# A change to a kernel

A Trainium2 kernel in Tile for eight cores. Each change is traced through the code before it is run; then its result is given, and at the end why.

## The inputs

From the reference program:

~~~python
kernel_name = 'mk_recurrent_d1_jaxref_r4_8a3611'
~~~

The reference program's inputs, by name, type and shape, before any split over the cores:

~~~text
L0_attn_x: bfloat16 [1, 4096, 256]
L0_attn_time_decay: bfloat16 [256]
L0_attn_time_first: bfloat16 [256]
L0_attn_time_mix_k: bfloat16 [1, 1, 256]
L0_attn_time_mix_v: bfloat16 [1, 1, 256]
L0_attn_time_mix_r: bfloat16 [1, 1, 256]
L0_attn_Wk: bfloat16 [256, 256]
L0_attn_Wv: bfloat16 [256, 256]
L0_attn_Wr: bfloat16 [256, 256]
L0_attn_Wo: bfloat16 [256, 256]
L0_ffn_cn_w1: bfloat16 [256, 256]
L0_ffn_cn_b1: bfloat16 [256]
L0_ffn_cn_w2: bfloat16 [256, 128]
L0_ffn_cn_b2: bfloat16 [128]
L0_ffn_cn_w3: bfloat16 [128, 64]
L0_ffn_cn_b3: bfloat16 [64]
L0_ffn_cn_w4: bfloat16 [64, 1]
L0_ffn_cn_b4: bfloat16 [1]
L0_ffn_gc_w1: bfloat16 [256, 128]
L0_ffn_gc_b1: bfloat16 [128]
L0_ffn_gc_w2: bfloat16 [128, 64]
L0_ffn_gc_b2: bfloat16 [64]
L0_ffn_gc_w3: bfloat16 [64, 1]
L0_ffn_gc_b3: bfloat16 [1]
L0_ffn_adaptive_range: bfloat16 [1]
~~~

## The kernel

This version passes the check below.

~~~python
import numpy as np
import ml_dtypes
from concourse import mybir
import concourse.bass as bass
from concourse.masks import make_identity
from concourse.libnrt import PhysicalAddress, get_dma_mask_from_physical, logical_to_physical_core_id
A = mybir.AluOpType
F = mybir.ActivationFunctionType
AX = mybir.AxisListType.X
f32 = mybir.dt.float32
bf = mybir.dt.bfloat16
LNEXP_SET = "natural_log_exp_and_others"
GELU_SET = "gelu_and_others"
EXP_SET = "exp_and_others"
def input_shard_spec():
    return {"L0_attn_x": (None, ("core_a", "core_b", "hbm"), None)}
def _rank_table():
    t = np.zeros((8, 128, 32), np.float32)
    for r in range(8):
        e = np.zeros((8, 2), np.float32)
        if r:
            e[r - 1] = 1.0
        t[r, :, 0:16] = e.reshape(-1)
        for j in range(8):
            t[r, :, 16 + j] = 512.0 * (r - 1 - j) if j < r else 0.0
            t[r, :, 24 + j] = 0.0 if j < r else 1e38
    return t
def _ramp_rows():
    n = 511 - np.arange(512)
    r = np.zeros((4, 512), np.float32)
    r[0::2] = 256 * (n // 256)
    r[1::2] = n % 256
    return r
def kernel(tc, ins, outs):
    nc = tc.nc
    with nc.allow_low_precision(reason="bf16 intermediates of a bf16 kernel"), tc.manual_schedule():
        _body(tc, nc, ins, outs[0])
def _body(tc, nc, ins, out):
    V, S, T, G, Y = nc.vector, nc.scalar, nc.tensor, nc.gpsimd, nc.sync
    I = {k.replace("L0_attn_", "").replace("L0_ffn_", ""): v[(slice(None),) * len(v.shape)] for k, v in ins.items()}
    RG = [list(range(8))]
    with tc.sbuf_pool(name="s", bufs=1) as P, \
            tc.psum_pool(name="pk", bufs=2) as PK, \
            tc.psum_pool(name="pr", bufs=1) as PR, \
            tc.psum_pool(name="ph", bufs=1) as PH, \
            tc.psum_pool(name="pm", bufs=3) as PM:
        def sb(name, shape, dt=bf):
            return P.tile(shape, dt, name=name)
        def mm(name, shape, dt=f32):
            return PM.tile(shape, dt, name=name, tag="mm")
        dump = PR.tile([128, 128], f32, name="dump", tag="tiny")
        def tiny(name, shape):
            return PR.tile(shape, f32, name=name, tag="tiny")
        def warm(n):
            for _ in range(n):
                T.matmul(dump[:, 0:128], lhsT=ident[:], rhs=ident[:], start=True, stop=True)
        xt = sb("xt", [128, 4, 256])
        xv = I["x"][0].rearrange("(n p) c -> p n c", p=128)
        Y.dma_start(out=xt[:, 2:4], in_=xv[:, 2:4])
        Y.dma_start(out=xt[:, 0:2], in_=xv[:, 0:2])
        W = {}
        def loadw(n):
            W[n] = sb("w_" + n, [128, 2, 256])
            Y.dma_start(out=W[n][:], in_=I[n].rearrange("(c p) d -> p c d", p=128))
        stA = sb("stA", [10, 128])
        stB = sb("stB", [7, 128])
        V.memset(stB[:], 0.0)
        def loadrow(q, t_, row, n):
            a = I[n]
            a = a[0, 0] if len(a.shape) == 3 else a
            q.dma_start(out=t_[row:row + 2, :], in_=a.rearrange("(c p) -> c p", p=128))
        loadrow(Y, stA, 4, "time_mix_k")
        loadw("Wk")
        loadrow(Y, stA, 6, "time_mix_v")
        loadrow(Y, stA, 8, "time_mix_r")
        loadw("Wv")
        loadw("Wr")
        loadw("cn_w1")
        gw1 = sb("gw1", [128, 2, 128])
        Y.dma_start(out=gw1[:], in_=I["gc_w1"].rearrange("(c p) d -> p c d", p=128))
        w2 = sb("w2", [128, 2, 128])
        Y.dma_start(out=w2[:], in_=I["cn_w2"].rearrange("(c p) d -> p c d", p=128))
        w3 = sb("w3", [128, 2, 128])
        V.memset(w3[:], 0.0)
        for h in range(2):
            Y.dma_start(out=w3[:, h, h * 64:h * 64 + 64], in_=I["cn_w3"])
        gw2 = sb("gw2", [128, 64])
        Y.dma_start(out=gw2[:], in_=I["gc_w2"])
        b1r = sb("b1r", [128, 128])
        V.memset(b1r[:], 0.0)
        Y.dma_start(out=b1r[0:2, :], in_=I["cn_b1"].rearrange("(c p) -> c p", p=128))
        brow = sb("brow", [1, 4])
        for n, w, row in (("cn_b2", 128, 0), ("gc_b1", 128, 1), ("cn_b3", 64, 2), ("gc_b2", 64, 3)):
            Y.dma_start(out=stB[row:row + 1, 0:w], in_=I[n].unsqueeze(0))
        Y.dma_start(out=stB[2:3, 64:128], in_=I["cn_b3"].unsqueeze(0))
        for n, row, o in (("cn_w4", 4, 0), ("gc_w3", 5, 0), ("cn_w4", 6, 64)):
            Y.dma_start(out=stB[row:row + 1, o:o + 64], in_=I[n].rearrange("p o -> o p"))
        for i, n in enumerate(("cn_b4", "gc_b3", "adaptive_range")):
            Y.dma_start(out=brow[:, i:i + 1], in_=I[n].unsqueeze(0))
        loadw("Wo")
        S.preload_act_table_set(LNEXP_SET)
        tenth = sb("tenth", [128, 1], f32)
        V.memset(tenth[:], 0.1)
        eps = sb("eps", [128, 1], f32)
        V.memset(eps[:], 1e-5)
        ones = sb("ones", [128, 256])
        V.memset(ones[:], 1.0)
        sgn = sb("sgn", [128, 2], f32)
        V.memset(sgn[0:64, 0:1], -1.0)
        V.memset(sgn[64:128, 0:1], 1.0)
        V.memset(sgn[0:64, 1:2], 1.0)
        V.memset(sgn[64:128, 1:2], -1.0)
        ident = sb("ident", [128, 128])
        make_identity(nc, ident[:])
        warm(30)
        loadrow(G, stA, 0, "time_decay")
        loadrow(G, stA, 2, "time_first")
        pid = G.partition_id()
        tab = sb("tab", [128, 32], f32)
        tdram = nc.inline_tensor(_rank_table(), "rank_table")
        G.dma_start(out=tab[:], in_=tdram[bass.ds(pid, 1)].rearrange("o p k -> (o p) k"))
        rrow = sb("rrow", [128, 512])
        V.memset(rrow[:], 0.0)
        w4r = sb("w4r", [128, 2, 128])
        V.memset(w4r[:], 0.0)
        rdram = nc.inline_tensor(_ramp_rows().astype(ml_dtypes.bfloat16), "ramp_rows")
        G.dma_start(out=rrow[0:4, :], in_=rdram[:, :])
        st = sb("st", [128, 4, 6], f32)
        mv = sb("mv", [128, 4, 2], f32)
        lnv = sb("lnv", [128, 4], f32)
        rstd = sb("rstd", [128, 4], f32)
        xn = sb("xn", [128, 4, 256])
        xT = sb("xT", [128, 2, 514])
        zero = sb("zero", [128, 1], f32)
        V.memset(zero[:], 0.0)
        def stats(h):
            for i in (2 * h, 2 * h + 1):
                V.bn_stats(st[:, i], xt[:, i])
            for i in (2 * h, 2 * h + 1):
                V.bn_aggr(mv[:, i], st[:, i])
            hs = slice(2 * h, 2 * h + 2)
            S.activation(lnv[:, hs], mv[:, hs, 1], F.Ln, bias=eps[:])
            S.activation(rstd[:, hs], lnv[:, hs], F.Exp, scale=-0.5)
        def norm_tile(i):
            V.tensor_scalar(xn[:, i], xt[:, i], mv[:, i, 0:1], rstd[:, i:i + 1], A.subtract, A.mult)
            tp = mm(f"tp{i}", [128, 2, 128], bf)
            for c in range(2):
                T.transpose(tp[:, c], xn[:, i, c * 128:(c + 1) * 128], ident[:])
            return tp
        def evac(i, tp):
            V.tensor_copy(xT[:, :, 2 + i * 128:130 + i * 128], tp[:])
        WA, WB = {}, {}
        col = sb("col", [128, 10], f32)
        om = sb("om", [128, 6], f32)
        def wtrans(n, c, pool=None):
            tp = mm(f"t{n}{c}", [128, 256], bf) if pool is None else PH.tile([128, 256], bf, name=f"t{n}{c}", tag=pool)
            for d in range(2):
                T.transpose(tp[:, d * 128:(d + 1) * 128], W[n][:, d, c * 128:(c + 1) * 128], ident[:])
            return tp
        def wevac(q, n, c, tp):
            if c == 0:
                WA[n] = sb("A" + n, [128, 2, 256])
                WB[n] = sb("B" + n, [128, 2, 256])
            S.activation(WA[n][:, c], tp[:], F.Copy, scale=col[:, 4 + 2 * q + c:5 + 2 * q + c])
            S.activation(WB[n][:, c], tp[:], F.Copy, scale=om[:, 2 * q + c:2 * q + c + 1])
        mine1 = sb("mine1", [128, 2], f32)
        stats(1)
        V.bn_stats(st[:, 0], xt[:, 0])
        V.bn_stats(st[:, 1], xt[:, 1])
        colp = mm("colp", [128, 10])
        T.matmul(colp[:], lhsT=stA[:], rhs=ident[0:10, 0:10], start=True, stop=True)
        S.activation(col[:], colp[:], F.Copy)
        S.activation(om[:], colp[:, 4:10], F.Copy, scale=-1.0, bias=1.0)
        t3 = norm_tile(3)
        t2 = norm_tile(2)
        V.bn_aggr(mv[:, 0], st[:, 0])
        V.bn_aggr(mv[:, 1], st[:, 1])
        S.activation(lnv[:, 0:2], mv[:, 0:2, 1], F.Ln, bias=eps[:])
        S.activation(rstd[:, 0:2], lnv[:, 0:2], F.Exp, scale=-0.5)
        V.tensor_copy(mine1[:], t3[:, :, 127])
        ev1 = sb("ev1", [128, 8, 2], f32)
        with tc.collective(replica_groups=RG, shared_outs=[ev1[:]], sems=1) as cc:
            inc = cc.remote_dma_broadcast_einops(ev1[:], mine1[:], remote_sem=cc.sems[0], repeat="R p f -> S p R f")
            cc.wait_inc(cc.sems[0], inc, acquire=[ev1[:]])
        wk0 = wtrans("Wk", 0, "h10")
        wk1 = wtrans("Wk", 1, "h11")
        evac(3, t3)
        ew0 = sb("ew0", [128, 2], f32)
        S.activation(ew0[:], col[:, 0:2], F.Exp)
        wevac(0, "Wk", 0, wk0)
        t1 = norm_tile(1)
        evac(2, t2)
        t0 = norm_tile(0)
        evac(1, t1)
        wevac(0, "Wk", 1, wk1)
        evac(0, t0)
        wn0 = sb("wn0", [128, 2], f32)
        G.tensor_scalar(wn0[:], ew0[:], -1.0, None, A.mult)
        w4c = sb("w4c", [128, 2, 4])
        wb = wn0[:].unsqueeze(2).to_broadcast([128, 2, 2])
        G.tensor_copy(w4c[:, :, 0:2], wb)
        G.tensor_tensor(w4c[:, :, 2:4], wb, w4c[:, :, 0:2], A.subtract)
        w4p = mm("w4p", [4, 2, 128], bf)
        wn = sb("wn", [128, 2], f32)
        G.tensor_tensor(wn[:], w4c[:, :, 0], w4c[:, :, 2], A.add)
        smp = tiny("smp", [128, 2])
        for c in range(2):
            for i in range(4):
                T.matmul(smp[:, c:c + 1], lhsT=xn[:, i, c * 128:(c + 1) * 128], rhs=ones[:, 0:1], start=(i == 0), stop=(i == 3))
        wv0 = wtrans("Wv", 0, "h10")
        for c in range(2):
            T.transpose(w4p[:, c], w4c[:, c], ident[:])
        S.activation(w4r[0:4], w4p[:], F.Copy)
        wevac(1, "Wv", 0, wv0)
        wv1 = wtrans("Wv", 1, "h11")
        wevac(1, "Wv", 1, wv1)
        for c in range(2):
            wevac(2, "Wr", c, wtrans("Wr", c))
        ind = sb("ind", [128, 512])
        G.memset(ind[:], 0.0)
        G.memset(ind[0:2, :], 1.0)
        G.affine_select(out=ind[0:2, :], in_=ind[0:2, :], compare_op=A.is_ge, fill=0.0, base=0, pattern=[[1, 512]], channel_multiplier=-256)
        G.affine_select(out=ind[0:2, :], in_=ind[0:2, :], compare_op=A.is_ge, fill=0.0, base=255, pattern=[[-1, 512]], channel_multiplier=256)
        k = [PK.tile([128, 512], f32, name=f"k{c}", tag="k") for c in range(2)]
        def proj(dst, n, c, ramp=False):
            cs_ = slice(c * 128, (c + 1) * 128)
            for i in range(2):
                T.matmul(dst, lhsT=WA[n][:, i, cs_], rhs=xT[:, i, 2:514], start=(i == 0), stop=False, skip_group_check=True)
            for i in range(2):
                T.matmul(dst, lhsT=WB[n][:, i, cs_], rhs=xT[:, i, 1:513], start=False, stop=(i == 1 and not ramp), skip_group_check=True)
            if ramp:
                T.matmul(dst, lhsT=w4r[:, c], rhs=rrow[:], start=False, stop=True, skip_group_check=True)
        pr1 = sb("pr1", [128, 8, 2], f32)
        V.tensor_tensor(pr1[:], ev1[:], tab[:, 0:16].rearrange("p (j f) -> p j f", j=8), A.mult)
        V.tensor_reduce(xT[:, :, 1], pr1[:].rearrange("p j f -> p f j"), AX, A.add)
        proj(k[0][:], "Wk", 0, ramp=True)
        proj(k[1][:], "Wk", 1, ramp=True)
        w1 = W["cn_w1"]
        w1t = sb("w1t", [128, 2, 256])
        V.tensor_scalar(w1t[:, 0], w1[:, 1], sgn[:, 0:1], None, A.mult)
        V.tensor_scalar(w1t[:, 1], w1[:, 0], sgn[:, 1:2], None, A.mult)
        X1 = sb("X1", [128, 4, 256])
        X2 = sb("X2", [128, 4, 256])
        def xpair(dst, wm, h):
            xp = mm(f"xp{h}", [128, 2, 256])
            for j in range(2):
                i = 2 * h + j
                for c in range(2):
                    T.matmul(xp[:, j], lhsT=xT[:, c, 2 + i * 128:130 + i * 128], rhs=wm[:, c], start=(c == 0), stop=(c == 1))
            return xp
        M = sb("M", [128, 2, 513], f32)
        mine2 = sb("mine2", [128, 8], f32)
        mx1 = sb("mx1", [128, 1], f32)
        we = sb("we", [128, 2, 512])
        v = sb("v", [128, 2, 512])
        junk = sb("junk", [128, 512])
        V.memset(M[:, :, 0], -1e38)
        ew = sb("ew", [128, 2], f32)
        V.tensor_scalar(ew[:], wn[:], -1.0, None, A.mult)
        sgb = sb("sgb", [128, 2], f32)
        V.tensor_tensor(sgb[:], wn[:], col[:, 2:4], A.add)
        V.tensor_scalar(sgb[:], sgb[:], -0.5, None, A.mult)
        WD = sb("WD", [128, 2, 8], f32)
        for c in range(2):
            V.scalar_tensor_tensor(WD[:, c], tab[:, 16:24], ew[:, c:c + 1], tab[:, 24:32], A.mult, A.add)
        V.tensor_copy(mine2[:, 6:8], smp[:])
        def mscan(c):
            V.tensor_tensor_scan(M[:, c, 1:513], zero[:].to_broadcast([128, 512]), k[c][:], -1e38, A.add, A.max)
        mscan(0)
        V.tensor_scalar(mine2[:, 0:1], M[:, 0, 512:513], -1.0, None, A.mult)
        V.tensor_reduce(mx1[:], k[1][:], AX, A.max)
        V.tensor_scalar(mine2[:, 3:4], mx1[:], -1.0, None, A.mult)
        vps = []
        for c in range(2):
            vp = mm(f"v{c}", [128, 512])
            proj(vp[:], "Wv", c)
            vps.append(vp)
        S.activation(we[:, 0], k[0][:], F.Exp, bias=mine2[:, 0:1], accum_out=mine2[:, 2:3])
        V.tensor_copy(v[:, 0], vps[0][:])
        S.activation(we[:, 1], k[1][:], F.Exp, bias=mine2[:, 3:4], accum_out=mine2[:, 5:6])
        for c in range(2):
            V.tensor_tensor_reduce(junk[:], we[:, c], vps[c][:], 1.0, 0.0, A.mult, A.add, accum_out=mine2[:, 3 * c + 1:3 * c + 2])
        tw = sb("tw", [128, 4, 256])
        for dst_, src_, sg_ in ((0, 128, 1.0), (64, 192, -1.0), (128, 0, -1.0), (192, 64, 1.0)):
            G.tensor_scalar(tw[:, :, dst_:dst_ + 64], xn[:, :, src_:src_ + 64], sg_, None, A.mult)
        ev2 = sb("ev2", [128, 8, 8], f32)
        with tc.collective(replica_groups=RG, shared_outs=[ev2[:]], sems=1) as cc:
            inc = cc.remote_dma_broadcast_einops(ev2[:], mine2[:], remote_sem=cc.sems[0], repeat="R p f -> S p R f")
            cc.wait_inc(cc.sems[0], inc, acquire=[ev2[:]])
        S.preload_act_table_set(GELU_SET)
        h1 = [PH.tile([128, 2, 256], f32, name=f"h1{h}", tag=f"h1{h}") for h in range(2)]
        def h1_init(h):
            T.matmul(h1[h][:].rearrange("p a b -> p (a b)"), lhsT=b1r[:], rhs=ind[:], start=True, stop=False, skip_group_check=True)
            for o in range(2):
                for c in range(2):
                    T.matmul(h1[h][:, o], lhsT=w1[:, c, o * 128:(o + 1) * 128], rhs=xT[:, c, 2 + h * 256:258 + h * 256], start=False, stop=False, skip_group_check=True)
        h1_init(0)
        cbp = tiny("cbp", [128, 10])
        T.matmul(cbp[:, 0:7], lhsT=stB[:], rhs=ident[0:7, 0:7], start=True, stop=True)
        T.matmul(cbp[:, 7:10], lhsT=ones[0:1, 0:128], rhs=brow[0:1, 0:3], start=True, stop=True)
        def wo_t(c):
            tp = mm(f"tWo{c}", [128, 256], bf)
            for d in range(2):
                T.transpose(tp[:, d * 128:(d + 1) * 128], W["Wo"][:, d, c * 128:(c + 1) * 128], ident[:])
            return tp
        h1_init(1)
        cb = sb("cb", [128, 4], f32)
        V.tensor_copy(cb[:], cbp[:, 0:4])
        w4b = sb("w4b", [128, 3])
        V.tensor_copy(w4b[:], cbp[:, 4:7])
        sc = sb("sc", [128, 4], f32)
        V.tensor_scalar(sc[:, 0:2], cbp[:, 7:9], 0.5, None, A.mult)
        V.tensor_scalar(sc[:, 2:3], cbp[:, 9:10], 0.3, None, A.mult)
        V.tensor_scalar(sc[:, 3:4], cbp[:, 9:10], 0.7, None, A.mult)
        mscan(1)
        e = sb("e", [128, 2, 512], f32)
        ea = sb("ea", [128, 2, 512], f32)
        eb = sb("eb", [128, 2, 512], f32)
        A2 = sb("A2", [128, 2, 512], f32)
        B2 = sb("B2", [128, 2, 512])
        th = sb("th", [128, 2, 512], f32)
        sg = sb("sg", [128, 2, 512])
        sr = sb("sr", [128, 2, 512])
        thr = sb("thr", [128, 2, 512])
        WoT = sb("WoT", [128, 2, 256])
        PQ = sb("PQ", [128, 2, 2], f32)
        pq8 = sb("pq8", [128, 2, 2, 8], f32)
        pS = sb("pS", [128, 2, 513])
        qS = sb("qS", [128, 2, 513])
        gm = sb("gm", [128, 2])
        gms = sb("gms", [128, 2], f32)
        NL = sb("NL", [128, 2, 8], f32)
        nO = sb("nO", [128, 2], f32)
        wt = sb("wt", [128, 2, 8], f32)
        Cc = sb("Cc", [128, 2], f32)
        e4 = ev2[:, :, 0:6].rearrange("p j (c s) -> p c s j", c=2)
        bv = sb("bv", [128, 2, 512])
        HS = (slice(0, 256), slice(256, 512))
        def scan(dst, c, h, data, init):
            V.tensor_tensor_scan(dst[:, c, 1 + 256 * h:257 + 256 * h], A2[:, c, HS[h]], data[:, c, HS[h]], init, A.mult, A.add)
        cs = sb("cs", [128, 3, 4], f32)
        cd = sb("cd", [128, 4], f32)
        negc = sb("negc", [128, 4], f32)
        g1 = sb("g1", [128, 2, 2, 256])
        g2 = sb("g2", [128, 2, 256])
        g3 = sb("g3", [128, 256])
        t4 = sb("t4", [128, 3, 4], f32)
        dg1 = sb("dg1", [128, 4, 128])
        dg2 = sb("dg2", [128, 4, 128])
        uu = sb("uu", [128, 4, 4], f32)
        base = sb("base", [128, 1], f32)
        num = sb("num", [128, 2, 512])
        den = sb("den", [128, 2, 512])
        qm = sb("qm", [128, 2, 512])
        gh1 = sb("gh1", [128, 1])
        gh2 = sb("gh2", [64, 1])
        thg = sb("thg", [128, 1], f32)
        def cyc_a(cy, h):
            if cy:
                for j in range(2):
                    t_ = 2 * h + j
                    for o in range(2):
                        osl = slice(o * 128, (o + 1) * 128)
                        dst = h1[h][:, o, j * 128:(j + 1) * 128]
                        if cy == 1:
                            T.matmul(dst, lhsT=X2[:, t_, osl], rhs=dg1[:, t_], start=False, stop=False, skip_group_check=True)
                        else:
                            T.matmul(dst, lhsT=X2[:, t_, osl], rhs=dg2[:, t_], start=False, stop=False, skip_group_check=True)
                            T.matmul(dst, lhsT=X1[:, t_, osl], rhs=dg2[:, t_], start=False, stop=True, skip_group_check=True)
            S.activation(g1[:, h], h1[h][:], F.Gelu)
        def cyc_b(cy, h):
            hp = mm(f"h2{cy}{h}", [128, 256])
            for c in range(2):
                T.matmul(hp[:], lhsT=w2[:, c], rhs=g1[:, h, c], start=(c == 0), stop=(c == 1))
            S.activation(g2[:, h], hp[:], F.Gelu, bias=cb[:, 0:1])
        def cyc_c(cy):
            hp = mm(f"h3{cy}", [128, 256])
            for h in range(2):
                T.matmul(hp[:], lhsT=w3[:, h], rhs=g2[:, h], start=(h == 0), stop=(h == 1))
            S.activation(g3[:], hp[:], F.Gelu, bias=cb[:, 2:3])
        arI = sb("arI", [128, 128])
        baseI = sb("baseI", [128, 128])
        up = sb("up", [128, 2, 4], f32)
        uq = sb("uq", [128, 2, 4], f32)
        def cyc_d(cy):
            h4p = mm(f"h4{cy}", [128, 4])
            for j in range(2):
                T.matmul(h4p[:, j:4:2], lhsT=g3[:, j * 128:(j + 1) * 128], rhs=w4b[:, 0:3:2], start=True, stop=True)
            S.activation(t4[:, cy], h4p[:], F.Tanh, scale=0.5, bias=sc[:, 0:1])
        def cyc_e1(h):
            for t_ in (2 * h, 2 * h + 1):
                V.scalar_tensor_tensor(dg2[:, t_], arI[:], t4[:, 1, t_:t_ + 1], baseI[:], A.mult, A.add)
        def mixers():
            G.tensor_scalar(cs[:, 1], t4[:, 1], sc[:, 2:3], base[:, 0:1], A.mult, A.add)
            G.tensor_tensor(uu[:, 0], negc[:], cs[:, 1], A.subtract)
            G.tensor_tensor(cd[:], negc[:], cs[:, 1], A.mult)
            G.tensor_tensor(uu[:, 2], cs[:, 0], cs[:, 1], A.add)
            G.tensor_scalar(uu[:, 1], cd[:], 1.0, None, A.add)
            G.tensor_scalar(up[:], uu[:, 0:2], sc[:, 2:3], None, A.mult)
            G.tensor_scalar(uq[:], uu[:, 0:2], base[:, 0:1], None, A.mult)
            G.tensor_tensor(uq[:], uq[:], uu[:, 1:3], A.add)
        def cyc_e2a():
            V.tensor_tensor(ab2[:], up[:], t4[:, 2].unsqueeze(1).to_broadcast([128, 2, 4]), A.mult)
        def cyc_e2b():
            V.tensor_tensor(ab3[:], ab2[:], uq[:], A.add)
        def diag3(ev, od, q=None):
            for t_ in ev:
                V.tensor_scalar(dg3[:, 0, t_], ident[:], ab3[:, 0, t_:t_ + 1], None, A.mult)
            for t_ in od:
                if q is None:
                    S.activation(dg3[:, 1, t_], ident[:], F.Copy, scale=ab3[:, 1, t_:t_ + 1])
                else:
                    q.tensor_scalar(dg3[:, 1, t_], ident[:], ab3[:, 1, t_:t_ + 1], None, A.mult)
        def rmul(i):
            ts_ = slice(i * 128, i * 128 + 128)
            V.tensor_tensor(rw[:, :, ts_], nd[:, :, ts_], rp[:, ts_].unsqueeze(1).to_broadcast([128, 2, 128]), A.mult)
        ab2 = sb("ab2", [128, 2, 4], f32)
        ab3 = sb("ab3", [128, 2, 4], f32)
        dg3 = sb("dg3", [128, 2, 4, 128])
        def sigma_th(c, h):
            S.activation(th[:, c, HS[h]], e[:, c, HS[h]], F.Tanh, scale=0.5, bias=sgb[:, c:c + 1])
        def sigma_sg(h, c=slice(0, 2)):
            G.tensor_scalar(sg[:, c, HS[h]], th[:, c, HS[h]], 0.5, 0.5, A.mult, A.add)
        def ndiff(h):
            G.tensor_tensor(num[:, :, HS[h]], pS[:, :, HS[h]], v[:, :, HS[h]], A.subtract)
        def nmul(h, m, c=slice(0, 2), q=G):
            q.tensor_tensor(num[:, c, HS[h]], num[:, c, HS[h]], m[:, c, HS[h]], A.mult)
        def nadd(h):
            G.tensor_tensor(num[:, :, HS[h]], num[:, :, HS[h]], v[:, :, HS[h]], A.add)
        def dqm(h):
            V.tensor_scalar(qm[:, :, HS[h]], qS[:, :, HS[h]], 1.0, None, A.subtract)
        def dden(h, hs=None):
            hs = HS[h] if hs is None else hs
            V.tensor_tensor(den[:, :, hs], qm[:, :, hs], sg[:, :, hs], A.mult)
        den1 = sb("den1", [128, 2, 256])
        dd = sb("dd", [128, 256], f32)
        rp = sb("rp", [128, 256])
        nd = sb("nd", [128, 2, 256])
        rd = sb("rd", [128, 2, 512])
        rw = sb("rw", [128, 2, 512])
        pp = sb("pp", [128, 128], f32)
        ri = sb("ri", [128, 128], f32)
        def spread(i):
            V.tensor_tensor(rp[:, i * 128:(i + 1) * 128], ri[:], dd[:, (1 - i) * 128:(2 - i) * 128], A.mult)
        def rwkv(i):
            ts_ = slice(i * 128, i * 128 + 128)
            sp = mm(f"sp{i}", [128, 256])
            for c in range(2):
                T.matmul(sp[:], lhsT=rw[:, c, ts_], rhs=WoT[:, c], start=(c == 0), stop=(c == 1))
            return sp
        def combine():
            V.tensor_reduce(gms[:], ev2[:, :, 6:8].rearrange("p j f -> p f j"), AX, A.add)
            V.tensor_scalar(gm[:], gms[:], 1.0 / 4096, None, A.mult)
            V.tensor_tensor(NL[:], e4[:, :, 0], WD[:], A.add)
            V.tensor_reduce(nO[:], NL[:], AX, A.min)
            V.scalar_tensor_tensor(Cc[:], ew[:], -512.0, nO[:], A.mult, A.subtract)
            V.tensor_tensor(wt[:], NL[:], nO[:].unsqueeze(2).to_broadcast([128, 2, 8]), A.subtract)
        def gap(c):
            V.scalar_tensor_tensor(e[:, c], M[:, c, 0:512], Cc[:, c:c + 1], k[c][:], A.max, A.subtract)
            if c == 0:
                V.tensor_scalar(ea[:, c], e[:, c], 0.0, None, A.min)
            G.tensor_scalar(eb[:, c], e[:, c], 0.0, None, A.max)
        def decay(c):
            S.activation(B2[:, c], eb[:, c], F.Exp, scale=-1.0)
            S.activation(A2[:, c], ea[:, c], F.Exp)
        def dg1_(t_):
            V.tensor_scalar(dg1[:, t_], ident[:], cs[:, 0, t_:t_ + 1], None, A.mult)
        def thr_(c):
            S.activation(thr[:, c], rps[c][:], F.Tanh, scale=0.5)
        cyc_a(0, 0)
        S.activation(v[:, 1], vps[1][:], F.Copy)
        cyc_a(0, 1)
        combine()
        cyc_b(0, 0)
        S.activation(WoT[:, 1], wo_t(1)[:], F.Copy, scale=0.5)
        cyc_b(0, 1)
        gcp0 = tiny("gcp0", [128, 1])
        for c in range(2):
            T.matmul(gcp0[:], lhsT=gw1[:, c], rhs=gm[:, c:c + 1], start=(c == 0), stop=(c == 1))
        S.activation(gh1[:], gcp0[:], F.Gelu, bias=cb[:, 1:2])
        S.activation(WoT[:, 0], wo_t(0)[:], F.Copy, scale=0.5)
        G.tensor_scalar(arI[:], ident[:], sc[:, 2:3], None, A.mult)
        gap(0)
        cyc_c(0)
        gcp1 = tiny("gcp1", [64, 1])
        T.matmul(gcp1[:], lhsT=gw2[:], rhs=gh1[:], start=True, stop=True)
        S.activation(gh2[:], gcp1[:], F.Gelu, bias=cb[0:64, 3:4])
        cyc_d(0)
        gap(1)
        gcp2 = tiny("gcp2", [128, 1])
        T.matmul(gcp2[:], lhsT=w4b[0:64, 1:2].to_broadcast([64, 128]), rhs=gh2[:], start=True, stop=True)
        S.activation(thg[:], gcp2[:], F.Tanh, scale=0.5, bias=sc[:, 1:2])
        x20 = xpair(X2, w1t, 0)
        S.preload_act_table_set(LNEXP_SET)
        S.activation(wt[:], wt[:], F.Exp, scale=-1.0)
        V.tensor_scalar(base[:], thg[:], sc[:, 3:4], 0.1, A.mult, A.add)
        V.tensor_copy(X2[:, 0:2], x20[:])
        V.tensor_scalar(cs[:, 0], t4[:, 0], sc[:, 2:3], base[:, 0:1], A.mult, A.add)
        V.tensor_scalar(ea[:, 1], e[:, 1], 0.0, None, A.min)
        decay(0)
        decay(1)
        x21 = xpair(X2, w1t, 1)
        V.tensor_tensor(pq8[:], e4[:, :, 1:3], wt[:].unsqueeze(2).to_broadcast([128, 2, 2, 8]), A.mult)
        dg1_(0)
        V.tensor_reduce(PQ[:], pq8[:], AX, A.add)
        G.tensor_scalar(negc[:], cs[:, 0], -1.0, None, A.mult)
        G.tensor_copy(pS[:, :, 0], PQ[:, :, 0])
        rps = []
        for c in range(2):
            rt = PK.tile([128, 512], f32, name=f"r{c}", tag="k")
            proj(rt[:], "Wr", c)
            rps.append(rt)
        S.preload_act_table_set(GELU_SET)
        V.tensor_tensor(bv[:, 0], B2[:, 0], v[:, 0], A.mult)
        dg1_(1)
        G.tensor_tensor(bv[:, 1, HS[0]], B2[:, 1, HS[0]], v[:, 1, HS[0]], A.mult)
        G.tensor_copy(qS[:, :, 0], PQ[:, :, 1])
        G.tensor_tensor(bv[:, 1, HS[1]], B2[:, 1, HS[1]], v[:, 1, HS[1]], A.mult)
        G.tensor_scalar(baseI[:], ident[:], base[:, 0:1], None, A.mult)
        scan(pS, 0, 0, bv, PQ[:, 0, 0:1])
        V.tensor_copy(X2[:, 2:4], x21[:])
        dg1_(2)
        dg1_(3)
        scan(qS, 0, 0, B2, PQ[:, 0, 1:2])
        scan(pS, 1, 0, bv, PQ[:, 1, 0:1])
        ndiff(0)
        scan(qS, 1, 0, B2, PQ[:, 1, 1:2])
        scan(pS, 0, 1, bv, pS[:, 0, 256:257])
        scan(pS, 1, 1, bv, pS[:, 1, 256:257])
        dqm(0)
        dump2 = tiny("dump2", [128, 512])
        def keep(n):
            for _ in range(n):
                T.matmul(dump2[:], lhsT=ident[:], rhs=xT[:, 0, 2:514], start=True, stop=True)
        cyc_a(1, 0)
        x10 = xpair(X1, w1, 0)
        keep(3)
        cyc_a(1, 1)
        cyc_b(1, 0)
        cyc_b(1, 1)
        sigma_th(0, 0)
        sigma_sg(0, 0)
        nmul(0, sg, 0)
        cyc_c(1)
        x11 = xpair(X1, w1, 1)
        sigma_th(1, 0)
        sigma_sg(0, 1)
        nmul(0, sg, 1)
        nadd(0)
        cyc_d(1)
        keep(1)
        for j in range(2):
            S.activation(X1[:, j], x10[:, j], F.Copy, scale=negc[:, j:j + 1])
        for j in range(2):
            V.tensor_scalar(X1[:, 2 + j], x11[:, j], negc[:, 2 + j:3 + j], None, A.mult)
        cyc_e1(0)
        cyc_e1(1)
        thr_(0)
        mixers()
        dden(0)
        scan(qS, 0, 1, B2, qS[:, 0, 256:257])
        V.tensor_scalar(den1[:], den[:, :, 0:256], 1.0, None, A.add)
        scan(qS, 1, 1, B2, qS[:, 1, 256:257])
        V.tensor_tensor(dd[:], den1[:, 0], den1[:, 1], A.mult)
        cyc_a(2, 0)
        cyc_a(2, 1)
        cyc_b(2, 0)
        cyc_b(2, 1)
        thr_(1)
        V.tensor_scalar(sr[:, 0], thr[:, 0], 0.5, 0.5, A.mult, A.add)
        nmul(0, sr, 0)
        V.tensor_tensor(pp[:], dd[:, 0:128], dd[:, 128:256], A.mult)
        V.reciprocal(ri[:], pp[:])
        V.tensor_scalar(sr[:, 1], thr[:, 1], 0.5, 0.5, A.mult, A.add)
        nmul(0, sr, 1)
        ndiff(1)
        keep(1)
        cyc_c(2)
        keep(1)
        sigma_th(0, 1)
        cyc_d(2)
        keep(4)
        sigma_th(1, 1)
        sigma_sg(1)
        nmul(1, sg)
        nadd(1)
        cyc_e2a()
        spread(0)
        cyc_e2b()
        V.tensor_tensor(nd[:, 0], num[:, 0, 0:256], den1[:, 1], A.mult)
        diag3((0, 1), (0, 1, 2))
        diag3((2, 3), ())
        diag3((), (3,), V)
        V.tensor_tensor(nd[:, 1], num[:, 1, 0:256], den1[:, 0], A.mult)
        spread(1)
        rmul(0)
        dqm(1)
        tz = sb("tz", [128, 2, 512])
        gz = sb("gz", [128, 4, 256])
        ot = [sb(f"ot{i}", [128, 256]) for i in range(4)]
        sgt = sb("sgt", [128, 4, 256])
        def gates(h):
            zp = PK.tile([128, 2, 256], f32, name=f"z{h}", tag="k")
            for j in range(2):
                T.matmul(zp[:, j], lhsT=dg3[:, 0, 2 * h + j], rhs=xn[:, 2 * h + j], start=True, stop=False)
                T.matmul(zp[:, j], lhsT=dg3[:, 1, 2 * h + j], rhs=tw[:, 2 * h + j], start=False, stop=True)
            S.activation(tz[:, h], zp[:].rearrange("p a b -> p (a b)"), F.Tanh, scale=0.5)
            return zp
        def gate(i, zp):
            h, j = divmod(i, 2)
            V.scalar_tensor_tensor(gz[:, i], tz[:, h, j * 256:(j + 1) * 256], 1.0, zp[:, j], A.add, A.mult)
        def weigh(i, sp):
            V.tensor_tensor(sgt[:, i], sp[:], gz[:, i], A.mult)
        def resid(i):
            V.tensor_tensor(ot[i][:], sgt[:, i], xt[:, i], A.add)
        z0 = gates(0)
        z1 = gates(1)
        sp0 = rwkv(0)
        rmul(1)
        keep(2)
        sp1 = rwkv(1)
        keep(2)
        T2, T3 = slice(256, 384), slice(384, 512)
        def nsr(ts_):
            V.tensor_tensor(num[:, :, ts_], num[:, :, ts_], sr[:, :, ts_], A.mult)
        def rmul_late(ts_):
            V.tensor_tensor(rw[:, :, ts_], num[:, :, ts_], rd[:, :, ts_], A.mult)
        gate(0, z0)
        dden(1, T2)
        weigh(0, sp0)
        dden(1, T3)
        resid(0)
        gate(1, z0)
        nsr(T2)
        weigh(1, sp1)
        nsr(T3)
        resid(1)
        ld = sb("ld", [128, 2, 256], f32)
        S.preload_act_table_set(LNEXP_SET)
        for ts_ in (T2, T3):
            lo = slice(ts_.start - 256, ts_.stop - 256)
            S.activation(ld[:, :, lo], den[:, :, ts_], F.Ln, bias=1.0)
            S.activation(rd[:, :, ts_], ld[:, :, lo], F.Exp, scale=-1.0)
        rmul_late(T2)
        sp2 = rwkv(2)
        gate(2, z1)
        weigh(2, sp2)
        rmul_late(T3)
        sp3 = rwkv(3)
        resid(2)
        gate(3, z1)
        weigh(3, sp3)
        resid(3)
        rc = [sb(f"rc{i}", [128, 7, 256]) for i in range(4)]
        ov = out[0].rearrange("(r n p) c -> n p r c", r=8, p=128)
        with tc.collective(replica_groups=RG, shared_outs=[r_[:] for r_ in rc], sems=4) as cc:
            for arm in tc.SwitchCoreId([mybir.EngineType.Pool, mybir.EngineType.SP], n=512):
                r = arm.logical % 8
                first = arm.logical - r
                par = arm.node_id_4 & 1
                dst = logical_to_physical_core_id(first, par, trn_type="TRN2")
                if r == 0:
                    tot = sum(bin(get_dma_mask_from_physical(logical_to_physical_core_id(first + q, par, trn_type="TRN2"), dst)).count("1") for q in range(1, 8))
                    cc.wait_entry_barrier(synchronizes=[r_[:] for r_ in rc])
                    for i in range(4):
                        Y.dma_start(out=ov[i][:, 0], in_=ot[i][:])
                        cc.wait_inc(cc.sems[i], tot, acquire=[rc[i][:]])
                        Y.dma_start(out=ov[i][:, 1:8], in_=rc[i][:])
                else:
                    pa = PhysicalAddress.from_phys(dst, node_id=arm.node_id_4)
                    mask = get_dma_mask_from_physical(int(arm) % 128, dst)
                    for i in range(4):
                        cc.remote_dma(rc[i][:, r - 1], ot[i][:], remote_sem=cc.sems[i], pid=pa.pnc, routing_id=pa.rid, dma_engine_mask=mask)
~~~

## The check

Each version is built for the chip and then run in the instruction-level simulator with its race detector on. The run must end, and the outputs must be finite and agree with the reference within bounds. A version can fail by a data race, a semaphore race, a deadlock, NaN or inf, wrong values, a read of memory that it has not written, or a refusal by the build. The simulator fills memory that was never written with NaN and refuses most reads of bytes that still belong to an earlier tile. Tile gives a tile its slot at its first write; tiles of one tag take their slots in the order in which the code first writes them, while other ready work may be reordered; a deadlock over slots is found when the kernel is built.

## Change 1, to the kernel above

~~~diff
--- before.py
+++ after.py
@@ -551,11 +551,10 @@
         keep(1)
         for j in range(2):
             S.activation(X1[:, j], x10[:, j], F.Copy, scale=negc[:, j:j + 1])
-        for j in range(2):
-            V.tensor_scalar(X1[:, 2 + j], x11[:, j], negc[:, 2 + j:3 + j], None, A.mult)
+        S.activation(X1[:, 3], x11[:, 1], F.Copy, scale=negc[:, 3:4])
+        V.tensor_scalar(X1[:, 2], x11[:, 0], negc[:, 2:3], None, A.mult)
         cyc_e1(0)
         cyc_e1(1)
-        thr_(0)
         mixers()
         dden(0)
         scan(qS, 0, 1, B2, qS[:, 0, 256:257])
@@ -566,32 +565,33 @@
         cyc_a(2, 1)
         cyc_b(2, 0)
         cyc_b(2, 1)
-        thr_(1)
+        thr_(0)
+        V.tensor_tensor(pp[:], dd[:, 0:128], dd[:, 128:256], A.mult)
         V.tensor_scalar(sr[:, 0], thr[:, 0], 0.5, 0.5, A.mult, A.add)
         nmul(0, sr, 0)
-        V.tensor_tensor(pp[:], dd[:, 0:128], dd[:, 128:256], A.mult)
         V.reciprocal(ri[:], pp[:])
+        keep(1)
+        cyc_c(2)
+        keep(1)
+        thr_(1)
+        cyc_d(2)
+        keep(4)
+        sigma_th(0, 1)
+        cyc_e2a()
         V.tensor_scalar(sr[:, 1], thr[:, 1], 0.5, 0.5, A.mult, A.add)
         nmul(0, sr, 1)
         ndiff(1)
-        keep(1)
-        cyc_c(2)
-        keep(1)
-        sigma_th(0, 1)
-        cyc_d(2)
-        keep(4)
+        cyc_e2b()
+        spread(0)
+        diag3((0, 1), (0, 1, 2))
         sigma_th(1, 1)
-        sigma_sg(1)
-        nmul(1, sg)
-        nadd(1)
-        cyc_e2a()
-        spread(0)
-        cyc_e2b()
-        V.tensor_tensor(nd[:, 0], num[:, 0, 0:256], den1[:, 1], A.mult)
-        diag3((0, 1), (0, 1, 2))
         diag3((2, 3), ())
         diag3((), (3,), V)
+        V.tensor_tensor(nd[:, 0], num[:, 0, 0:256], den1[:, 1], A.mult)
         V.tensor_tensor(nd[:, 1], num[:, 1, 0:256], den1[:, 0], A.mult)
+        V.tensor_scalar(sg[:, :, HS[1]], th[:, :, HS[1]], 0.5, 0.5, A.mult, A.add)
+        T2, T3 = slice(256, 384), slice(384, 512)
+        nmul(1, sg)
         spread(1)
         rmul(0)
         dqm(1)
@@ -616,25 +616,22 @@
         z0 = gates(0)
         z1 = gates(1)
         sp0 = rwkv(0)
+        def rmul_late(ts_):
+            V.tensor_tensor(rw[:, :, ts_], num[:, :, ts_], rd[:, :, ts_], A.mult)
+        gate(0, z0)
         rmul(1)
         keep(2)
         sp1 = rwkv(1)
         keep(2)
-        T2, T3 = slice(256, 384), slice(384, 512)
-        def nsr(ts_):
-            V.tensor_tensor(num[:, :, ts_], num[:, :, ts_], sr[:, :, ts_], A.mult)
-        def rmul_late(ts_):
-            V.tensor_tensor(rw[:, :, ts_], num[:, :, ts_], rd[:, :, ts_], A.mult)
-        gate(0, z0)
+        weigh(0, sp0)
         dden(1, T2)
-        weigh(0, sp0)
-        dden(1, T3)
         resid(0)
         gate(1, z0)
-        nsr(T2)
+        dden(1, T3)
         weigh(1, sp1)
-        nsr(T3)
+        V.tensor_tensor(num[:, :, HS[1]], num[:, :, HS[1]], v[:, :, HS[1]], A.add)
         resid(1)
+        nmul(1, sr, q=V)
         ld = sb("ld", [128, 2, 256], f32)
         S.preload_act_table_set(LNEXP_SET)
         for ts_ in (T2, T3):
@@ -644,11 +641,11 @@
         rmul_late(T2)
         sp2 = rwkv(2)
         gate(2, z1)
+        gate(3, z1)
+        rmul_late(T3)
         weigh(2, sp2)
-        rmul_late(T3)
         sp3 = rwkv(3)
         resid(2)
-        gate(3, z1)
         weigh(3, sp3)
         resid(3)
         rc = [sb(f"rc{i}", [128, 7, 256]) for i in range(4)]
~~~

### Trace

1. The diff, hunk by hunk.
 - Hunk 1: `X1[:, 3]` moves to ScalarE and `X1[:, 2]` stays on VectorE. Both read PSUM tile `x11` (tag `mm`). `thr_(0)` leaves this place.
 - Hunk 2a: `thr_(0)` now follows `cyc_b(2, 1)` and `thr_(1)` follows `cyc_c(2)`. `pp` moves ahead of `sr[:, 0]`. These touch `thr`, `sr`, `num`, `pp`, `ri` and the tag `k` tiles `rps`.
 - Hunk 2b: `cyc_e2a`, `cyc_e2b`, `spread(0)` and `diag3` move ahead of `sigma_th(1, 1)`. The upper half of `sg` moves from GpSimd to VectorE. `nadd(1)` goes, and `T2, T3` are defined earlier.
 - Hunk 3: `gate(0, z0)` moves before `rmul(1)`. `nsr` is removed; a VectorE add of `v` and `nmul(1, sr, q=V)` take its place. `dden(1, T2)` and `dden(1, T3)` move.
 - Hunk 4: `gate(3, z1)` and `rmul_late(T3)` move before `weigh(2, sp2)`.

2. Hunk 1, indices. The removed loop had j=0 as `X1[:, 2]` from `x11[:, 0]` with `negc[:, 2:3]`, and j=1 as `X1[:, 3]` from `x11[:, 1]` with `negc[:, 3:4]`. The new pair names the same three slices for each. `S.activation(..., F.Copy, scale=negc[:, 3:4])` has the form already used for `X1[:, j]`: fp32 PSUM in, bf16 SBUF out, an fp32 `[128, 1]` scale. ScalarE may read PSUM. `negc` is written whole by GpSimd, `G.tensor_scalar(negc[:], cs[:, 0], ...)`, well before.

3. Can the two reads of `x11` collide? It is [128, 2, 256] fp32, which is 2048 bytes and one bank. The Trainium skill's PSUM page says that two engines on one bank and quadrant at once raise a collision, two reads included. Here both are ordinary instructions on one Tile tensor, and Tile's bank tracker serializes any same-bank pair of two engines within a tensor. VectorE therefore waits for ScalarE. ScalarE waits only for the matmuls of `xpair(X1, w1, 1)`, issued before `cyc_d(1)`. No cycle arises, and `cyc_a(2, 1)` waits for both writers of X1 tiles 2 and 3.

4. Tag `mm`, three slots. First writes near here are xp0, h210, h211, h31, xp1, h41, h220, h221, h32, h42, sp0, sp1, sp2, sp3. The diff leaves this order alone. Can a release now come too late? At h41, xp0 and xp1 hold two slots and h41 takes the third; h31 was freed by the Gelu into `g3`. For h220 and h221, xp0 is freed by the two ScalarE copies, xp1 by the new pair, and h41 by the Tanh into `t4[:, 1]`. All stand earlier in the code. h32 and h42 follow Gelu readers.

5. sp tiles. sp0, sp1 and sp2 can hold three slots. sp3 needs one freed: `weigh(0, sp0)` stands before `resid(0)`, long before `sp3 = rwkv(3)`. It needs only sp0 and `gate(0, z0)`, so that closes.

6. Tag `k`, two slots, held by r0 and r1. z0 and z1 need their readers finished. `thr_(0)` reads `rps[0]`, `thr_(1)` reads `rps[1]`, and both still precede `gates(0)`. ScalarE order is: Gelus of `cyc_b(2, ...)`, `thr_(0)`, Gelu of `cyc_c(2)`, `thr_(1)`, Tanh of `cyc_d(2)`, `sigma_th(0, 1)`, three dg3 copies, `sigma_th(1, 1)`, then the `tz` writes. No reader lies behind the z matmuls.

7. Is there a cross-engine cycle in hunk 2? VectorE runs `pp`, `sr[:, 0]` (needs `thr_(0)`), `ri`, `cyc_e2a` (needs `t4[:, 2]` from ScalarE's `cyc_d(2)`), `sr[:, 1]`, `cyc_e2b`, `spread(0)`, the diagonals, `nd`, `sg`. ScalarE reaches `cyc_d(2)` after work that depends on TensorE's `cyc_a(2)`, whose inputs `X1` and `dg2` ScalarE and VectorE wrote earlier. ScalarE's dg3 copies wait on `ab3`, written before VectorE waits for `th`. VectorE's `sg` waits on `sigma_th(1, 1)`, behind those copies, which by then have `ab3`. No cycle.

8. GpSimd in the same region: `nmul(0, sr, 0)`, `nmul(0, sr, 1)`, `ndiff(1)`, `nmul(1, sg)`. The second waits for `sr[:, 1]`, which VectorE issues before `nd`. `nd[:, 0]` and `nd[:, 1]` come after both products in the code, so they take `num` already multiplied by `sr`. The last GpSimd product waits for `sg`. VectorE's only wait on it is the later add of `v`. No cycle.

9. Are `th` and `sg` complete when read? The new VectorE line reads `th[:, :, HS[1]]`: c=0 from `sigma_th(0, 1)`, c=1 from `sigma_th(1, 1)`, both earlier in the code. It writes sg columns 256 to 511 of both c with constants 0.5 and 0.5, as `sigma_sg(1)` did. The lower half still comes from `sigma_sg(0, 0)` and `sigma_sg(0, 1)`.

10. Arithmetic of the late half. Before: num = pS − v, times sg, plus v, times sr per 128 columns. After: `ndiff(1)`, `nmul(1, sg)` on GpSimd, VectorE `num + v`, then `nmul(1, sr, q=V)`. The order and the bf16 intermediates are the same. Does the first `rmul_late(T2)` see the `sr` factor? `nmul(1, sr, q=V)` covers 256 to 511 and stands ahead of the loop that makes `rd`. `sr` was written over all 512 columns for both c. `ndiff(1)` reads pS columns 256 to 511, written by the first-half and second-half scans. Closed.

11. The denominator. `dden(1, T2)` needs `qm` from `dqm(1)` and the new `sg`; both precede it. `dden(1, T3)` follows `gate(1, z0)` and precedes the Ln of T3 (columns 384 to 511). `T2` is bound before each use, and no call of `nsr` remains. `sigma_sg`, `nadd` and `nmul` are still defined.

12. The early half. `spread(0)` reads `ri`, made by the reciprocal of `pp`, and `dd`. `spread(1)` precedes `rmul(1)`. `rmul(0)` reads columns 0 to 127 of both `nd` rows, and both are written before it. Closed.

13. Hunk 3 on TensorE. Its order is z0, z1, sp0, keep, sp1. Moving `gate(0, z0)` ahead of `rmul(1)` makes sp1 wait, through VectorE, on `tz[:, 0]`. That needs z0 only, and z0 is ahead of sp1. All eight dg3 diagonals are written: `(0, 1)` and `(2, 3)` for plane 0, `(0, 1, 2)` and `(3,)` for plane 1.

14. Hunk 4. `gate(3, z1)` needs `tz[:, 1]`, written before the LNEXP load. `rmul_late(T3)` needs the T3 `rd`, which ScalarE makes without waiting for VectorE's sp2 work. `weigh(2, sp2)` needs sp2, whose `rw` T2 is already written. `weigh(3, sp3)` still follows `gate(3, z1)`.

15. Legality and tables. The new VectorE operations have two bf16 SBUF inputs starting at partition 0, so no quadrant mismatch arises. GpSimd takes no PSUM operand. Tanh, Gelu and Copy all run before the LNEXP load, so no function strays across a table set. No new tile is made.

16. Weighing. No fault was found on any schedule. The riskiest new access is the split read of `x11` by ScalarE and VectorE in one bank, closed by Tile's same-bank ordering on that tensor. Next is the handover of upper `num` from GpSimd to VectorE, closed by the overlapping slices of `nmul(1, sg)` and the `num + v` line, which Tile orders. The forecast is that the version passes.

Verdict before the run: it passes the check (chance of passing: 92 in 100).

### Result

The version passed the check.

## Why change 1 passed

A near version read memory that it had not written, or went out of bounds:

~~~text
concourse.bass_interp.WorkerFailure: Worker process crashed during simulation: 1 (exit code 1), 2 (exit code 1), 3 (exit code 1), 4 (exit code 1), 5 (exit code 1), 6 (exit code 1), 7 (exit code 1), 8 (exit code 1)
Worker 1 raised RuntimeError: Attempt to read data for sbuf tensor gz_715 (id: 122) accessed memory that's uninitialized
(The other workers' errors are in this exception's `raised`, and on stderr.)
~~~

From that version to this one:

~~~diff
--- before.py
+++ after.py
@@ -641,4 +641,5 @@
         rmul_late(T2)
         sp2 = rwkv(2)
+        gate(2, z1)
         gate(3, z1)
         rmul_late(T3)
~~~

The place where it could most easily have broken is the regrouped tail, where `gate(3, z1)` was moved up beside `gate(2, z1)`. `weigh(i, sp)` computes `sp[:]` times `gz[:, i]`, and slice i of `gz` is written by `gate(i, zp)` alone. In the version that passed all four exist: `gate(0, z0)` stands before `weigh(0, sp0)`, `gate(1, z0)` before `weigh(1, sp1)`, and `gate(2, z1)` and `gate(3, z1)` before `weigh(2, sp2)`.

The near version differs by one line: it lacks `gate(2, z1)`. There `weigh(2, sp2)` read `gz[:, 2]`, which nothing had written, and all eight workers crashed; worker 1's message names `gz_715` as "uninitialized". The message does not print the slice, but no other slice loses its writer.

The rule is the check's own: memory never written may as a rule not be read by an ordinary operation such as the multiply in `weigh`. Tile orders accesses that the code makes; it cannot supply a missing write.

The rest of the rewrite keeps its producers too. The upper half of `sg` has its VectorE write before `nmul(1, sg)`, and the new add of `v` and `nmul(1, sr, q=V)` replace `nadd(1)` and `nsr` in the same arithmetic order, before `rmul_late(T2)`.

The trace in hindsight. The forecast was right. Steps 9 to 11 and 14 carry it: each rewritten buffer has its writer before its reader. Step 14 checked `gate(3, z1)` but never said that `gate(2, z1)` still writes `gz[:, 2]`, the line the near version lacks.

Step 4 stands: its xp0 and xp1 are `x10` and `x11`, the tiles of the two `xpair(X1, w1, ...)` calls. `x20` and `x21` carry the same names, but they are made and read earlier.

Step 15 is false in one detail: the new VectorE write of `sg` has a single fp32 input, `th`, not two bf16 inputs; its conclusion stands, since one input cannot mismatch in quadrant. Step 1 is loose on `diag3`: only its first call moves ahead of `sigma_th(1, 1)`, and the other two still follow it. The build settles the doubts over slots, and the pass those over cycles for the simulator only; the `x11` collision on a chip is not run.

To carry over. When a change regroups calls that each write one slice of a shared tile, pair every reading slice index with its own writing call, as `weigh(2, sp2)` with `gate(2, z1)`.
